# A change to a kernel

A Trainium2 kernel in raw Bass. Each change is traced through the code before it is run; then its result is given, and at the end why.

## The inputs

From the reference program:

~~~python
kernel_name = 'mk_gnn_preln_d1_gnn_r32_3cd6ac'
~~~

The reference program's inputs, by name, type and shape:

~~~text
x: float32 [50000, 512]
src: int32 [25000]
dst: int32 [25000]
edge_attr_20: float32 [25000, 20]
edge_attr_3: float32 [25000, 3]
edge_weight: float32 [25000]
L0_gnn_W_in2f_s: float32 [128, 128]
L0_gnn_W_in2f_v: float32 [128, 128]
L0_gnn_Wf1: float32 [20, 128]
L0_gnn_bf1: float32 [128]
L0_gnn_Wf2: float32 [128, 768]
L0_gnn_bf2: float32 [768]
L0_gnn_W1_s: float32 [256, 128]
L0_gnn_W1_v: float32 [256, 128]
L0_gnn_W2_s: float32 [128, 128]
L0_gnn_W2_v: float32 [128, 128]
~~~

## The kernel

This version passes the check below. Parts that the changes do not touch are left out, as marked.

~~~python
import math
from contextlib import ExitStack
import concourse.bass as bass
from concourse import mybir
F32 = mybir.dt.float32
I32 = mybir.dt.int32
BF16 = mybir.dt.bfloat16
ALU = mybir.AluOpType
ACT = mybir.ActivationFunctionType
P = 128
N_NODES = 50000
N_EDGES = 25000
D = 512
C = 128
N_RBF = 20
EPS = 1e-5
LOG2 = math.log(2.0)
Y0 = 1.0 / math.sqrt(4.0 * math.pi)
Y1_SCALE = math.sqrt(3.0 / (4.0 * math.pi))
RANK_TILES = -(-N_EDGES // P)
CHUNK = 7
N_CHUNKS = RANK_TILES // CHUNK
UNROLL = 4
UNITS = (4, 3)
LAG = 4
DIGIT = 256
HIGHS = N_NODES // DIGIT + 1
ACT_HIGHS = (1, 3, 5)
HIGH_SLOTS = 3
PAD_KEY = HIGHS * DIGIT - 1
ATTR = 4 + N_RBF
REC = 32
W_NODE, W_SOURCE, W_WEIGHT, W_VEC, W_RBF = 0, 1, 2, 3, 6
GROUP = 4
REAL = P - 1
N_GROUPS = -(-N_EDGES // (GROUP * REAL))
SORTED = RANK_TILES * P
PAD_ROWS = 11
N_ROWS = 1 + SORTED + PAD_ROWS * P
SKIP = 65536.0
SLOTS = 4
assert RANK_TILES % CHUNK == 0 and N_CHUNKS % UNROLL == 0 and N_GROUPS % SLOTS == 2
assert N_ROWS > GROUP * REAL * (N_GROUPS + 2) + 1
COPY_CHUNKS = 100
COPY_FIRST = 22
COPY_PER_CHUNK = 3
def at_least(eng, sem, value):
    if not (isinstance(value, int) and value <= 0):
        eng.wait_ge(sem, value)
def wait_apart(eng, sem, value, passed):
    eng.wait_ge(sem, value)
    eng.sem_inc(passed, 1)
def gnn_kernel(nc, x, src_cols, src_rows, dst_cols, attrs, w_in_s, w_in_v, wf1, bf1, wf2, bf2,
               w1_s, w1_v, w2_s, w2_v, out):
    table = nc.dram_tensor("records_by_node", [N_ROWS, REC], F32, kind="Internal").ap()
    ctx = ExitStack()
    with ctx:
        def sb(name, shape, dt=F32):
            return ctx.enter_context(nc.sbuf_tensor(name, shape, dt))
        def sem(name):
            return ctx.enter_context(nc.semaphore(name))
        ident = sb("ident", [P, P])
        ones_m = sb("ones_m", [P, P])
        after = sb("after", [P, P])
        before = sb("before", [P, UNITS[0] * P])
# ... lines 66 to 73 left out
        def part(room, start, *dims, dt=F32):
            per = 2 if dt == BF16 else 1
            flat = room[:, start:start + math.prod(dims) // per]
            if dt != F32:
                flat = flat.bitcast(dt)
            if len(dims) == 1:
                return flat
            names = "abcd"[:len(dims)]
            return flat.rearrange(f"p ({' '.join(names)}) -> p {' '.join(names)}", **dict(zip(names, dims)))
        TILE_KEYS = CHUNK * P
# ... lines 84 to 88 left out
        count, upto, base = (part(y_room, n * 2 * DIGIT, 2, DIGIT) for n in range(3))
# ... lines 90 to 101 left out
        row_total = sb("row_total", [P, 2])
        row_base = sb("row_base", [P, 2])
        looked = sb("looked", [P, 2, CHUNK])
        same = sb("same", [P, 2, CHUNK])
        place = sb("place", [P, CHUNK])
        place_i = sb("place_i", [P, UNROLL, CHUNK], I32)
        recs = sb("recs", [P, UNROLL, CHUNK, REC])
        padrec = sb("padrec", [P, PAD_ROWS, REC])
        wraw = sb("wraw", [P, 8, C])
        wf2_raw = sb("wf2_raw", [P, 4 * C])
        w_t = sb("w_t", [P, 2, C])
        wf1_sb = sb("wf1_sb", [N_RBF, C])
        bf1_sb = sb("bf1_sb", [P, 1])
        bf2_sb = sb("bf2_sb", [P, 4])
        wf2_sb = sb("wf2_sb", [P, 4, C])
        w_a, w_b, m_a, m_b, u_c, u_d, w2_sb = (
            sb(n, [P, C]) for n in ("w_a", "w_b", "m_a", "m_b", "u_c", "u_d", "w2_sb"))
        rec = sb("rec", [P, SLOTS, GROUP, REC + 1])
        scat_i = sb("scat_i", [P, SLOTS, GROUP], I32)
        xg = sb("xg", [P, SLOTS, GROUP, D])
        xs = sb("xs", [P, SLOTS, GROUP, D])
        stats = sb("stats", [P, GROUP, 6])
        mv = sb("mv", [P, GROUP, 2])
        sq = sb("sq", [P, GROUP, 3])
        sq_sum = sb("sq_sum", [P, GROUP])
        idx_f = sb("idx_f", [P, 3, GROUP])
        minus_mean = sb("minus_mean", [P, GROUP])
        var = sb("var", [P, 8])
        rsq = sb("rsq", [P, 2, 8])
        newt = sb("newt", [P, 4, 8])
        scale = sb("scale", [P, 2, GROUP])
        unit = sb("unit", [P, SLOTS, GROUP, 3])
        gsum = sb("gsum", [P, 2, 3, GROUP, C])
        sel = sb("sel", [P, 2, GROUP, P])
        ft_sb = sb("ft_sb", [N_RBF, GROUP * P])
        fa = sb("fa", [P, 3, GROUP * P])
        fr = sb("fr", [P, GROUP * P])
        sp_t = sb("sp_t", [P, GROUP * P])
        sp_m = sb("sp_m", [P, GROUP * P])
        h_t = sb("h_t", [P, 5, GROUP * P])
        w_sb = sb("w_sb", [P, 4, GROUP * P])
        zq = sb("zq", [P, 2, C])
        s_sb = sb("s_sb", [P, GROUP, C])
        ba = sb("ba", [P, 3, GROUP * P])
        br = sb("br", [P, GROUP * P])
        ssp_t = sb("ssp_t", [P, GROUP * P])
        psum = [ctx.enter_context(nc.psum_tensor(f"bank{i}", [P, 512], F32)) for i in range(8)]
        FB = psum[0:4]
        b_sq, b_z, b_seg, b_s = psum[4:8]
        counts_ps, off_ps, look_ps = psum[0], psum[1], psum[2:6]
        S = {}
        for n in """keys_in iotas consts digits_made dig_made onehots_free onehots_made counts_upper counts_split
                    totals_made offsets_made base_made counts_moved onehot_t_made looked_up look_free high_far_made high_made high_t_far high_t_made
                    same_made hist_step place_summed places_made pads_made pads_out
                    weights_in weights_t weights_tc weights_u weights_made copied
                    idx_made squares rsq_made newton scale_made unit_made
                    stats_made mv_made mean_made var_made h_made g_first g_part pre_made
                    keyb_ready ft_ready h1_ready t_ready j_ready w_ready sq_ready z_ready seg_ready st_ready s2_ready
                    ft_copied h1_read f_exp f_ln t_copied w_copied sq_copied s_copied st_read b_exp b_ln
                    sel_made sel_done sp_done prod_done y_made v_added ssp_done s_added zeroed pool_passed dve_passed carried carry_start f_abs b_abs ys_made hirow_made""".split():
            S[n] = sem(n)
        chunk_keys = [sem(f"chunk_keys{h}") for h in range(2)]
        chunk_recs = [sem(f"chunk_recs{h}") for h in range(UNROLL)]
        chunk_out = [sem(f"chunk_out{h}") for h in range(UNROLL)]
        rec_in = [sem(f"rec_in{k}") for k in range(SLOTS)]
        xg_in = [sem(f"xg_in{k}") for k in range(SLOTS)]
        xs_in = [sem(f"xs_in{k}") for k in range(SLOTS)]
        rows_out = [sem(f"rows_out{k}") for k in range(SLOTS)]
        SORT_LOOPS = N_CHUNKS // UNROLL
        N_LOOPS = N_GROUPS // SLOTS
        def steps(eng, step, first):
            for s in range(first, SLOTS):
                step(s, s // SLOTS, s % SLOTS)
            with eng.Fori(1, N_LOOPS) as i:
                for k in range(SLOTS):
                    step(SLOTS * i + k, i, k)
            for s in range(SLOTS * N_LOOPS, N_GROUPS):
                step(s, N_LOOPS, s % SLOTS)
        def loads(i, k, ahead, per):
            return per * 16 * (i + (k + ahead) // SLOTS + 1)
        block = ctx.enter_context(nc.Block())
        @block.sync
        def _(sp):
            sp.dma_start(key_i[:], src_cols).then_inc(S["keys_in"], 16)
            sp.dma_start(dst_i[:], dst_cols).then_inc(S["keys_in"], 16)
            for n, w in enumerate((w_in_s, w_in_v, w1_s[0:2 * C:2, :], w1_s[1:2 * C:2, :],
                                   w1_v[0:2 * C:2, :], w1_v[1:2 * C:2, :], w2_s, w2_v)):
                sp.dma_start(wraw[:, n, :], w).then_inc(S["weights_in"], 16)
            sp.dma_start(wf2_raw[:], wf2[:, 0:4 * C]).then_inc(S["weights_in"], 16)
            sp.dma_start(wf1_sb[:], wf1).then_inc(S["weights_in"], 16)
            sp.dma_start(bf1_sb[:], bf1.rearrange("(c a) -> c a", a=1)).then_inc(S["weights_in"], 16)
            for v in range(2):
                sp.dma_start(bf2_sb[:, 2 * v:2 * v + 2],
                             bf2[2 * C * v:2 * C * (v + 1)].rearrange("(c a) -> c a", a=2)).then_inc(S["weights_in"], 16)
            rows = src_rows.rearrange("(a n) -> a n", a=1)
            attr = attrs.rearrange("p (t w) -> p t w", w=ATTR)
            sp.wait_ge(S["consts"], 2)
            def load_keys(c, h):
                sp.dma_start(keyrow[:, h, :], rows[:, bass.ds(c * TILE_KEYS, TILE_KEYS)].to_broadcast([P, TILE_KEYS])).then_inc(chunk_keys[h], 16)
            def load_recs(c, hh):
                sp.dma_start(recs[:, hh, :, 2:2 + ATTR], attr[:, bass.ds(c * CHUNK, CHUNK), :]).then_inc(chunk_recs[hh], 16)
            for hh in range(UNROLL):
                if hh < 2:
# ... lines 205 to 209 left out
            def copy(c):
                sp.dma_start(o5[bass.ds(c * per, per), :], x5[bass.ds(c * per, per), :]).then_inc(S["copied"], 16)
            for c in range(COPY_FIRST):
                copy(c)
            def next_chunk(c, i, hh):
                sp.wait_ge(S["same_made"], (c - 1) * CHUNK + 2)
                load_keys(c, hh % 2)
                if not isinstance(i, int):
                    sp.wait_ge(chunk_out[hh], i * (16 * CHUNK))
                    load_recs(c, hh)
                for n in range(COPY_PER_CHUNK):
                    copy(c * COPY_PER_CHUNK + (COPY_FIRST + n - 2 * COPY_PER_CHUNK))
            for c in range(2, UNROLL):
                next_chunk(c, 0, c)
            with sp.Fori(1, SORT_LOOPS) as i:
                for hh in range(UNROLL):
                    next_chunk(UNROLL * i + hh, i, hh)
            for c in range(COPY_FIRST + (N_CHUNKS - 2) * COPY_PER_CHUNK, COPY_CHUNKS):
                copy(c)
            sp.wait_ge(S["pads_made"], 3)
            sp.dma_start(table[0:1, :], padrec[0:1, 0, :]).then_inc(S["pads_out"], 16)
            sp.dma_start(table[1 + SORTED:N_ROWS, :].rearrange("(p a) w -> p a w", a=PAD_ROWS), padrec[:]).then_inc(S["pads_out"], 16)
            sp.wait_ge(S["pads_out"], 32)
            for hh in range(UNROLL):
                sp.wait_ge(chunk_out[hh], 16 * CHUNK * SORT_LOOPS)
            def load_rec(g, slot):
                src = bass.AP(table.tensor, g * (GROUP * REAL * REC), [[REC, P], [REAL * REC, GROUP], [1, REC + 1]])
                sp.dma_start(rec[:, slot, :, :], src).then_inc(rec_in[slot], 16)
            for g in range(SLOTS):
                load_rec(g, g)
            with sp.Fori(0, N_LOOPS) as i:
                for k in range(SLOTS):
                    s = SLOTS * i + k
                    sp.wait_ge(S["sel_done"], s + 1)
                    sp.wait_ge(S["ft_ready"], s + 1)
                    sp.wait_ge(S["scale_made"], 2 * s + 2)
                    load_rec(s + SLOTS, k)
            for k in range(SLOTS):
                sp.wait_ge(rows_out[k], 16 * GROUP * len(range(k, N_GROUPS, SLOTS)))
            for k in range(2):
                sp.wait_ge(rec_in[(N_GROUPS + k) % SLOTS], 16 * (N_LOOPS + 1))
        @block.gpsimd
        def _(g):
            pool = nc.gpsimd
            pool.iota(iota_f[:], [[1, DIGIT]], base=0, channel_multiplier=0, allow_small_or_imprecise_dtypes=True).then_inc(S["iotas"], 1)
            pool.iota(iota_p[:], [[P, 2]], base=0, channel_multiplier=1, allow_small_or_imprecise_dtypes=True).then_inc(S["iotas"], 1)
            pool.memset(ones_m[:], 1.0).then_inc(S["consts"], 1)
            pool.memset(recs[:], 0.0).then_inc(S["consts"], 1)
            pool.memset(zeros_b[:], 0.0).then_inc(S["consts"], 1)
            g.wait_ge(S["consts"], 3)
            for m, sign, op in ((ident[:], 1, ALU.is_equal), (after[:], -1, ALU.is_gt), (before[:, (UNITS[0] - 1) * P:UNITS[0] * P], 1, ALU.is_gt)):
                pool.affine_select(out=m, in_=ones_m[:], compare_op=op, fill=0.0, base=0,
                                   pattern=[[-sign, P]], channel_multiplier=sign).then_inc(S["consts"], 1)
            pool.memset(before[:, 0:(UNITS[0] - 1) * P], 1.0).then_inc(S["consts"], 1)
            pool.memset(padrec[:], 1.0).then_inc(S["pads_made"], 1)
            g.wait_ge(S["pads_made"], 1)
            pool.memset(padrec[:, :, W_NODE], float(PAD_KEY)).then_inc(S["pads_made"], 1)
            pool.memset(padrec[:, :, W_SOURCE].bitcast(I32), 0).then_inc(S["pads_made"], 1)
            pool.memset(xs[:], 0.0).then_inc(S["zeroed"], 1)
            pool.memset(var[:], 1.0).then_inc(S["zeroed"], 1)
            last_row = g.to_reg(N_ROWS - 1)
            last_node = g.to_reg(N_NODES - 1)
            with g.Fori(0, SORT_LOOPS) as i:
                for hh in range(UNROLL):
                    c = UNROLL * i + hh
                    g.wait_ge(S["places_made"], c + 1)
                    g.sem_inc(S["pool_passed"], 1)
                    for j in range(CHUNK):
                        pool.indirect_dma_start(table, bass.IndirectOffsetOnAxis(ap=place_i[:, hh, j:j + 1], axis=0),
                                                recs[:, hh, j, :], None, bounds_check=last_row, oob_is_err=False).then_inc(chunk_out[hh], 16)
            def rows(b, slot):
                g.wait_ge(S["s_added"], b + 1)
                g.wait_ge(S["copied"], 16 * COPY_CHUNKS)
                g.sem_inc(S["pool_passed"], 1)
                for j in range(GROUP):
                    pool.indirect_dma_start(out, bass.IndirectOffsetOnAxis(ap=scat_i[:, slot, j:j + 1], axis=0),
                                            xs[:, slot, j, :], None, bounds_check=last_node, oob_is_err=False).then_inc(rows_out[slot], 16)
            def step(s, i, k):
                q = (k + 3) % SLOTS
                n = s + 3
                if n < N_GROUPS + 1 if isinstance(n, int) else True:
                    g.wait_ge(rec_in[q], loads(i, k, 3, 1))
                    at_least(g, S["t_ready"], 5 * s)
                    g.sem_inc(S["pool_passed"], 1)
# ... lines 294 to 296 left out
                                                bounds_check=last_node, oob_is_err=False).then_inc(xg_in[q], 16)
                    vec = rec[:, q, :, W_VEC:W_VEC + 3]
                    at_least(g, S["rsq_made"], 2 * n)
                    pool.tensor_tensor(sq[:], vec, vec, ALU.mult).then_inc(S["squares"], 1)
                    g.wait_ge(S["squares"], 3 * n + 1)
                    pool.tensor_tensor(sq_sum[:], sq[:, :, 0], sq[:, :, 1], ALU.add).then_inc(S["squares"], 1)
                    g.wait_ge(S["squares"], 3 * n + 2)
                    at_least(g, S["newton"], 4 * n)
                    pool.tensor_tensor(var[:, 4:8], sq_sum[:], sq[:, :, 2], ALU.add).then_inc(S["squares"], 1)
                if not isinstance(s, int) or s >= 1:
                    rows(s - 1, (k - 1) % SLOTS)
                p = s + 2
                if not isinstance(p, int) or 0 <= p < N_GROUPS:
                    z = (k + 2) % SLOTS
                    at_least(g, rows_out[z], loads(i, k, -2, GROUP))
                    at_least(g, S["idx_made"], 5 * p + 5)
                    g.sem_inc(S["pool_passed"], 1)
                    for j in range(GROUP):
                        pool.indirect_dma_start(xs[:, z, j, :], None, x,
                                                bass.IndirectOffsetOnAxis(ap=scat_i[:, z, j:j + 1], axis=0),
                                                bounds_check=last_node, oob_is_err=False).then_inc(xs_in[z], 16)
                if not isinstance(n, int) or n < N_GROUPS + 1:
                    at_least(g, rows_out[q], loads(i, k, -1, GROUP))
                    node, following = rec[:, q, :, W_NODE], rec[:, q, :, REC]
                    pool.tensor_tensor(idx_f[:, 0, :], following, node, ALU.subtract).then_inc(S["idx_made"], 1)
                    wait_apart(g, S["idx_made"], 5 * n + 1, S["pool_passed"])
                    pool.tensor_scalar(idx_f[:, 1, :], idx_f[:, 0, :], 1.0, -SKIP, ALU.min, ALU.mult).then_inc(S["idx_made"], 1)
                    g.wait_ge(S["idx_made"], 5 * n + 2)
                    pool.tensor_tensor(idx_f[:, 2, :], idx_f[:, 1, :], node, ALU.add).then_inc(S["idx_made"], 1)
                    wait_apart(g, S["idx_made"], 5 * n + 3, S["pool_passed"])
                    pool.tensor_scalar(scat_i[:, q, :], idx_f[:, 2, :], SKIP, None, ALU.add).then_inc(S["idx_made"], 1)
                    wait_apart(g, S["idx_made"], 5 * n + 4, S["pool_passed"])
                    pool.memset(scat_i[0:1, q, :], int(SKIP)).then_inc(S["idx_made"], 1)
                if not isinstance(p, int) or p < N_GROUPS:
                    g.wait_ge(S["rsq_made"], 2 * n + 2)
                    pool.tensor_tensor(newt[:, 0, :], rsq[:, 1, :], rsq[:, 1, :], ALU.mult).then_inc(S["newton"], 1)
                    g.wait_ge(S["newton"], 4 * n + 1)
                    pool.tensor_tensor(newt[:, 1, :], newt[:, 0, :], var[:], ALU.mult).then_inc(S["newton"], 1)
                    wait_apart(g, S["newton"], 4 * n + 2, S["pool_passed"])
                    pool.tensor_scalar(newt[:, 2, :], newt[:, 1, :], -0.5, 1.5, ALU.mult, ALU.add).then_inc(S["newton"], 1)
                    g.wait_ge(S["newton"], 4 * n + 3)
                    at_least(g, S["unit_made"], n)
                    pool.tensor_tensor(newt[:, 3, :], newt[:, 2, :], rsq[:, 1, :], ALU.mult).then_inc(S["newton"], 1)
                    g.wait_ge(S["newton"], 4 * n + 4)
                    at_least(g, S["y_made"], 4 * s)
                    pool.tensor_tensor(unit[:, q, :, :], rec[:, q, :, W_VEC:W_VEC + 3],
                                       newt[:, 3, 4:8].rearrange("p (g a) -> p g a", a=1).to_broadcast([P, GROUP, 3]),
                                       ALU.mult).then_inc(S["unit_made"], 1)
                    if not isinstance(p, int) or p >= 0:
                        z = (k + 2) % SLOTS
                        at_least(g, S["sel_done"], s + 1)
                        pool.tensor_tensor(scale[:, k % 2, :], newt[:, 3, 0:4], rec[:, z, :, W_WEIGHT], ALU.mult).then_inc(S["scale_made"], 1)
                        wait_apart(g, S["scale_made"], 2 * p + 1, S["pool_passed"])
                        pool.memset(scale[0:1, k % 2, :], 1.0).then_inc(S["scale_made"], 1)
            g.wait_ge(S["zeroed"], 2)
            steps(g, step, -3)
            rows(N_GROUPS - 1, (N_GROUPS - 1) % SLOTS)
            g.wait_ge(xg_in[N_GROUPS % SLOTS], 16 * GROUP * (N_LOOPS + 1))
        @block.scalar
        def _(a):
            act = nc.scalar.activation
            root = 1.0 / math.sqrt(C)
            mix = 1.0 / math.sqrt(2 * C)
            nc.scalar.preload_act_table_set("natural_log_exp_and_others")
            a.sem_inc(S["high_made"], HIGH_SLOTS)
            def highs(tiles, slots, hh, n, free=None):
                for m, (j, slot) in enumerate(zip(tiles, slots)):
                    a.wait_ge(S["high_made"], n + m + 1)
                    act(high_far[:, slot, :], iota_b[:, 0:HIGHS], ACT.Abs, bias=dig[:, hh, 3, j:j + 1]).then_inc(S["high_far_made"], 1)
                for m, (j, slot) in enumerate(zip(tiles, slots)):
                    if free is not None:
                        a.wait_ge(S["onehots_free"], free + j + 1)
                    a.wait_ge(S["high_far_made"], n + m + 1)
                    act(onehot[:, j, 0, 0:HIGHS], high_far[:, slot, :], ACT.Relu, scale=-1.0, bias=1.0).then_inc(S["high_made"], 1)
            with a.Fori(0, SORT_LOOPS) as i:
                for hh in range(UNROLL):
                    c = UNROLL * i + hh
                    a.wait_ge(S["dig_made"], c + 1)
                    highs(ACT_HIGHS, range(HIGH_SLOTS), hh, c * len(ACT_HIGHS), free=c * CHUNK)
            a.wait_ge(S["weights_in"], 16 * 13)
            a.wait_ge(S["weights_t"], 1)
            act(w_t[:], b_sq[:, 0:2 * C].rearrange("p (a c) -> p a c", a=2), ACT.Copy).then_inc(S["weights_tc"], 1)
            for n, (dst, src, factor) in enumerate((
                    (w_a, wraw[:, 0, :], root), (w_b, wraw[:, 1, :], root),
                    (m_a, wraw[:, 2, :], mix * Y0), (m_b, wraw[:, 3, :], mix * Y1_SCALE / math.sqrt(3.0)),
                    (w2_sb, wraw[:, 6, :], root))):
                act(dst[:], src, ACT.Copy, scale=factor).then_inc(S["weights_made"], 1)
            for v in range(2):
                for b in range(2):
                    cols = wf2_raw[:, 2 * C * v:2 * C * (v + 1)].rearrange("p (c a) -> p a c", a=2)[:, b, :]
                    act(wf2_sb[:, 2 * v + b, :], cols, ACT.Copy).then_inc(S["weights_made"], 1)
            a.wait_ge(S["weights_u"], 1)
            act(u_c[:], b_z[:, 0:C], ACT.Copy, scale=mix * root * Y1_SCALE).then_inc(S["weights_made"], 1)
            act(u_d[:], b_z[:, C:2 * C], ACT.Copy, scale=mix * root * Y0).then_inc(S["weights_made"], 1)
            def upper_counts(c, e):
                a.wait_ge(S["counts_moved"], 2 * c + e + 1)
                a.wait_ge(S["looked_up"], c * CHUNK + (UNITS[0] - UNITS[1] if e == 0 else UNITS[0]))
                act(counts_sb[:, e, 0, :, :], counts_ps[:].rearrange("p (a b) -> p a b", a=2), ACT.Copy).then_inc(S["counts_upper"], 1)
            def chunks(i, first=False):
                for hh in range(UNROLL):
# ... lines 397 to 406 left out
                    at_least(a, S["high_t_made"], c)
                    act(high_far_t[:], hirow, ACT.Abs, bias=minus_p[:]).then_inc(S["high_t_far"], 1)
                    if not (first and hh == 0):
                        a.wait_ge(S["counts_moved"], 2 * c + 1)
                    highs((4, 5), (0, 1), hh, n + 4)
                    a.wait_ge(S["high_t_far"], c + 1)
                    act(onehot_t[:, h, 0, :], high_far_t[:], ACT.Relu, scale=-1.0, bias=1.0).then_inc(S["high_t_made"], 1)
                    upper_counts(c, 1)
                    highs((6,), (2,), hh, n + 6)
# ... lines 416 to 418 left out
            def t_copy(f, i):
                a.wait_ge(S["t_ready"], 5 * f + i + 1)
                at_least(a, S["j_ready"], 5 * f)
                act(h_t[:, i, :], FB[(3 + i) % 4][:], ACT.Copy).then_inc(S["t_copied"], 1)
            def w_copy(f, i):
                bank, bias = ((0, 0), (1, 2), (3, 1), (1, 3))[i]
                a.wait_ge(S["w_ready"], 4 * f + i + 1)
                at_least(a, S["prod_done"], 6 * f)
                act(w_sb[:, i, :], FB[bank][:], ACT.Identity, bias=bf2_sb[:, bias:bias + 1]).then_inc(S["w_copied"], 1)
            def sq_copy(b, k, j):
                a.wait_ge(S["sq_ready"], 4 * b + j + 1)
                act(y[:, k % 2, j, 0:C], b_sq[:, 0:C], ACT.Copy).then_inc(S["ys_made"], 1)
                act(zq[:, j % 2, :], b_sq[:, C:2 * C], ACT.Copy).then_inc(S["sq_copied"], 1)
            def s_copy(b, j):
                a.wait_ge(S["seg_ready"], 4 * b + j + 1)
                at_least(a, S["st_ready"], b)
                act(s_sb[:, j, :], b_seg[:, 0:C], ACT.Copy).then_inc(S["s_copied"], 1)
            def carry(t, par, j):
                a.wait_ge(S["v_added"], t + 1)
                a.wait_ge(S["y_made"], t + 2)
                a.wait_ge(S["ys_made"], t + 2)
                act(y[0:1, par, j, :], b_seg[0:1, :], ACT.Copy).then_inc(S["carried"], 1)
            def normalise(p, z, tiles):
                a.wait_ge(S["mean_made"], p + 1)
                for j in tiles:
                    act(xg[:, z, j, :], xg[:, z, j, :], ACT.Relu, bias=minus_mean[:, j:j + 1]).then_inc(S["h_made"], 1)
            def step(s, i, k):
                b, f, n = s, s + 1, s + 3
                prep, early = (not isinstance(s, int) or 0 <= s + 2 < N_GROUPS), (not isinstance(s, int) or s + 3 < N_GROUPS)
                z = (k + 2) % SLOTS
                known = isinstance(s, int)
                back, front, pre = (not known or s >= 0), (not known or 0 <= s + 1 < N_GROUPS), (not known or s + 2 < N_GROUPS)
                if front:
                    a.wait_ge(S["ft_ready"], f + 1)
                    at_least(a, S["h1_ready"], f)
                    act(ft_sb[:], FB[1][0:N_RBF, :], ACT.Copy).then_inc(S["ft_copied"], 1)
                if front:
                    a.wait_ge(S["h1_ready"], f + 1)
                    at_least(a, S["f_exp"], f)
                    act(fa[:, 0, :], FB[2][:], ACT.Abs, bias=bf1_sb[:]).then_inc(S["f_abs"], 1)
                if back:
                    sq_copy(b, k, 0)
                if front:
                    at_least(a, S["sp_done"], f)
                    act(fr[:], FB[2][:], ACT.Relu, bias=bf1_sb[:]).then_inc(S["h1_read"], 1)
                    a.wait_ge(S["f_abs"], f + 1)
                    at_least(a, S["f_ln"], f)
                    act(fa[:, 1, :], fa[:, 0, :], ACT.Exp, scale=-1.0).then_inc(S["f_exp"], 1)
                if back:
                    sq_copy(b, k, 1)
                    carry(4 * b - 1, k % 2, 0)
                if front:
                    a.wait_ge(S["f_exp"], f + 1)
                    act(fa[:, 2, :], fa[:, 1, :], ACT.Ln, bias=1.0).then_inc(S["f_ln"], 1)
                    t_copy(f, 0)
                if back:
# ... lines 475 to 496 left out
                if pre:
                    at_least(a, S["var_made"], s + 3)
                    a.wait_ge(S["squares"], 3 * n + 3)
                    at_least(a, S["rsq_made"], 2 * n)
                    act(rsq[:, 0, :], var[:], ACT.Ln).then_inc(S["rsq_made"], 1)
                    a.wait_ge(S["rsq_made"], 2 * n + 1)
                    at_least(a, S["newton"], 4 * n)
                    act(rsq[:, 1, :], rsq[:, 0, :], ACT.Exp, scale=-0.5).then_inc(S["rsq_made"], 1)
                if front:
                    w_copy(f, 1)
# ... lines 507 to 511 left out
                if back:
                    s_copy(b, 3)
                    a.wait_ge(S["st_ready"], b + 1)
                    at_least(a, S["b_exp"], b)
                    act(ba[:, 0, :], b_s[:], ACT.Abs).then_inc(S["b_abs"], 1)
                    at_least(a, S["ssp_done"], b)
                    act(br[:], b_s[:], ACT.Relu).then_inc(S["st_read"], 1)
                if front:
                    w_copy(f, 3)
                if back:
                    a.wait_ge(S["b_abs"], b + 1)
                    at_least(a, S["b_ln"], b)
                    act(ba[:, 1, :], ba[:, 0, :], ACT.Exp, scale=-1.0).then_inc(S["b_exp"], 1)
                    a.wait_ge(S["b_exp"], b + 1)
                    act(ba[:, 2, :], ba[:, 1, :], ACT.Ln, bias=1.0).then_inc(S["b_ln"], 1)
# ... lines 527 to 532 left out
        def _(pe):
            mm, tr = nc.tensor.matmul, nc.tensor.transpose
            def add_counts(slot):
                for c in range(2):
                    rows = min(HIGHS - P * c, P)
                    m = mm(counts_ps[0:rows, DIGIT * c:DIGIT * (c + 1)], onehot[:, slot, 0, P * c:P * c + rows], onehot[:, slot, 1, :],
                           start=False, stop=False, skip_group_check=True)
                return m
# ... lines 541 to 559 left out
            mm(off_ps[:, 1:2], after[:], row_total[:, 1:2], start=True, stop=False)
            mm(off_ps[:, 1:2], ones_m[:], row_total[:, 0:1], start=False, stop=True).then_inc(S["offsets_made"], 1)
            pe.wait_ge(S["base_made"], 1)
            mm(counts_ps[:], ident[:], base.rearrange("p a b -> p (a b)"), start=True, stop=False, skip_group_check=True).then_inc(S["counts_moved"], 1)
            with pe.Fori(0, SORT_LOOPS) as i:
                for hh in range(UNROLL):
                    for e, start in enumerate((0, UNITS[0])):
                        tiles = range(start, start + UNITS[e])
                        pe.wait_ge(S["counts_split"], 2 * (UNROLL * i + hh) + e + 1)
                        for j in tiles:
                            pe.wait_ge(S["onehots_made"], RANK_TILES + (UNROLL * i + hh) * CHUNK + j + 1)
                            pe.wait_ge(S["high_made"], N_CHUNKS * len(ACT_HIGHS) + (UNROLL * i + hh) * CHUNK + j + HIGH_SLOTS + 1)
                            m = add_counts(j)
                        m.then_inc(S["counts_moved"], 1)
# ... lines 574 to 585 left out
            def scalars_out(b):
                pe.wait_ge(S["ssp_done"], b + 1)
                pe.wait_ge(S["st_read"], b + 1)
                for j in range(GROUP):
                    m = mm(b_s[:, tile[j]], ssp_t[:, tile[j]], w2_sb[:], start=True, stop=True)
                m.then_inc(S["s2_ready"], 1)
            def step(s, i, k):
# ... lines 593 to 597 left out
                def t_item(n):
                    bank = FB[(3 + n) % 4]
                    for j in range(GROUP):
                        if n == 4:
                            src = gsum[:, fp, 2, j, :]
                        elif n == 0:
                            src = xg[:, q, j, 0:C]
                        else:
                            src = xg[:, q, j, C:D].rearrange("p (c i) -> p i c", i=3)[:, n - 1, :]
                        m = tr(bank[:, tile[j]], src, ident[:])
                    m.then_inc(S["t_ready"], 1)
                def w_item(n):
                    bank, col = ((0, 0), (1, 2), (3, 1), (1, 3))[n]
                    mm(FB[bank][:], wf2_sb[:, col, :], sp_t[:], start=True, stop=True).then_inc(S["w_ready"], 1)
                def j_item(bank, w, n):
                    mm(FB[bank][:], w[:], h_t[:, n, :], start=True, stop=True).then_inc(S["j_ready"], 1)
                def scalar_messages(j):
                    at_least(pe, S["sq_copied"], 4 * b + j)
                    mm(b_sq[:, 0:C], prod[:, bp, 0, tile[j]], m_a[:], start=True, stop=False)
                    mm(b_sq[:, 0:C], prod[:, bp, 2, tile[j]], m_b[:], start=False, stop=True)
                    mm(b_sq[:, C:2 * C], prod[:, bp, 1, tile[j]], u_c[:], start=True, stop=True).then_inc(S["sq_ready"], 1)
                def vector_messages(j):
                    at_least(pe, S["y_made"], 4 * b + j)
                    for c in range(3):
                        m = mm(b_z[:, c * C:(c + 1) * C], prod[:, bp, 3 + c, tile[j]], u_d[:], start=True, stop=True)
                    m.then_inc(S["z_ready"], 1)
                def segment(j):
                    pe.wait_ge(S["y_made"], 4 * b + j + 1)
                    pe.wait_ge(S["carried"], 4 * b + j + 1)
                    mm(b_seg[:], sel[:, bp, j, :], y[:, bp, j, :], start=True, stop=True).then_inc(S["seg_ready"], 1)
                if front:
                    pe.wait_ge(rec_in[q], loads(i, k, 1, 1))
                    at_least(pe, S["w_copied"], 4 * f)
                    for j in range(GROUP):
                        m = tr(FB[1][0:N_RBF, tile[j]], rec[:, q, j, W_RBF:W_RBF + N_RBF], ident[:])
                    m.then_inc(S["ft_ready"], 1)
                if not known or s >= 1:
                    scalars_out(b - 1)
                if front:
                    pe.wait_ge(S["ft_copied"], f + 1)
                    at_least(pe, S["prod_done"], 6 * f - 2)
                    mm(FB[2][:], wf1_sb[:], ft_sb[:], start=True, stop=True).then_inc(S["h1_ready"], 1)
                    at_least(pe, S["prod_done"], 6 * f)
                    for j in range(GROUP):
                        m = tr(FB[0][:, tile[j]], rec[:, q, j, W_NODE:W_NODE + 1].to_broadcast([P, P]), ident[:])
                    m.then_inc(S["keyb_ready"], 1)
                if back:
                    pe.wait_ge(S["prod_done"], 6 * b + 6)
                    scalar_messages(0)
                    vector_messages(0)
                    scalar_messages(1)
                if front:
                    pe.wait_ge(S["pre_made"], 4 * f + 4)
                    t_item(0)
# ... lines 652 to 655 left out
                if front:
                    pe.wait_ge(S["sel_made"], 4 * f + 4)
                    t_item(1)
                    pe.wait_ge(S["ft_copied"], f + 1)
                    t_item(2)
                if back:
# ... lines 662 to 694 left out
                        m = tr(b_s[:, tile[j]], s_sb[:, j, :], ident[:])
                    m.then_inc(S["st_ready"], 1)
                if front:
                    pe.wait_ge(S["w_copied"], 4 * f + 2)
                    w_item(3)
                    pe.wait_ge(S["prod_done"], 6 * f + 2)
                    j_item(2, w_b, 1)
                    pe.wait_ge(S["w_copied"], 4 * f + 3)
                    j_item(3, w_b, 2)
                    pe.wait_ge(S["prod_done"], 6 * f + 3)
                    j_item(0, w_b, 3)
            pe.wait_ge(S["weights_made"], 11)
            mm(b_seg[:, 0:DIGIT], zeros_b[:, 0:P], zeros_b[:], start=True, stop=True)
            mm(b_seg[:, DIGIT:2 * DIGIT], zeros_b[:, 0:P], zeros_b[:], start=True, stop=True).then_inc(S["carry_start"], 1)
            steps(pe, step, -1)
            scalars_out(N_GROUPS - 1)
        @block.vector
        def _(d):
            v = nc.vector
            d.sem_inc(S["look_free"], len(look_ps))
            d.sem_inc(S["same_made"], 2)
            d.wait_ge(S["keys_in"], 32)
            v.tensor_single_scalar(digit_i[:, 0, :], key_i[:], 8, ALU.arith_shift_right).then_inc(S["digits_made"], 1)
            v.tensor_single_scalar(digit_i[:, 1, :], key_i[:], DIGIT - 1, ALU.bitwise_and).then_inc(S["digits_made"], 1)
            d.wait_ge(S["iotas"], 2)
# ... lines 720 to 722 left out
            v.tensor_copy(digits[:, 0:2, 0:RANK_TILES], digit_i[:]).then_inc(S["digits_made"], 1)
            v.tensor_scalar(minus_p[:], iota_p[:, 0:1], -1.0, None, ALU.mult).then_inc(S["digits_made"], 1)
            d.wait_ge(S["digits_made"], 5)
            v.tensor_scalar(digits[:, 3, 0:RANK_TILES], digits[:, 0, 0:RANK_TILES], -1.0, None, ALU.mult).then_inc(S["digits_made"], 1)
            d.wait_ge(S["digits_made"], 7)
            v.tensor_copy(digits[:, :, RANK_TILES:RANK_TILES + CHUNK], digits[:, :, 0:CHUNK]).then_inc(S["digits_made"], 1)
            v.tensor_copy(dig[:, 0, :, :], digits[:, :, 0:CHUNK]).then_inc(S["dig_made"], 1)
            d.wait_ge(S["digits_made"], 8)
            def next_digits(c, hh):
                v.tensor_copy(dig[:, (hh + 1) % UNROLL, :, :], digits[:, :, bass.ds((c + 1) * CHUNK, CHUNK)]).then_inc(S["dig_made"], 1)
            def onehots(hh, j, high):
                if high:
                    v.tensor_scalar(onehot[:, j, 0, 0:HIGHS], iota_b[:, 0:HIGHS], dig[:, hh, 0, j:j + 1], None, ALU.is_equal)
                v.tensor_scalar(onehot[:, j, 1, :], iota_b[:], dig[:, hh, 1, j:j + 1], None, ALU.is_equal).then_inc(S["onehots_made"], 1)
            with d.Fori(0, SORT_LOOPS) as i:
                for hh in range(UNROLL):
# ... lines 739 to 744 left out
            d.wait_ge(S["onehots_free"], RANK_TILES + CHUNK)
            v.tensor_copy(count.rearrange("p a b -> p (a b)"), counts_ps[:]).then_inc(S["hist_step"], 1)
            d.wait_ge(S["hist_step"], 1)
            d.wait_ge(S["consts"], 7)
            for c in range(2):
                v.tensor_tensor_scan(upto[:, c, :], before[:, 0:DIGIT], count[:, c, :], 0.0, ALU.mult, ALU.add).then_inc(S["hist_step"], 1)
            d.wait_ge(S["hist_step"], 3)
            v.tensor_copy(row_total[:], upto[:, :, DIGIT - 1]).then_inc(S["totals_made"], 1)
            d.wait_ge(S["totals_made"], 1)
            v.tensor_tensor(upto, upto, count, ALU.subtract).then_inc(S["hist_step"], 1)
            d.wait_ge(S["offsets_made"], 1)
            v.tensor_scalar(row_base[:], off_ps[:, 0:2], 1.0, None, ALU.add).then_inc(S["hist_step"], 1)
            d.wait_ge(S["hist_step"], 5)
            for c in range(2):
                m = v.tensor_scalar(base[:, c, :], upto[:, c, :], row_base[:, c:c + 1], None, ALU.add)
            m.then_inc(S["base_made"], 1)
            def look(bank, slot, hh, j, t):
                d.wait_ge(S["looked_up"], t + 1 + UNITS[0])
                d.wait_ge(S["look_free"], t - 2 + len(look_ps) + 1)
                v.scalar_tensor_tensor(out=junk_look[:, slot, :], in0=iota_f[:], scalar=dig[:, hh, 1, j:j + 1],
                                       in1=look_ps[bank][:, 0:DIGIT], op0=ALU.is_equal, op1=ALU.mult,
                                       accum_out=looked[:, hh % 2, j:j + 1]).then_inc(S["look_free"], 1)
            def places(c, hh):
                h = hh % 2
                d.wait_ge(S["look_free"], (c + 1) * CHUNK + len(look_ps))
                v.tensor_tensor(place[:], looked[:, h, :], same[:, h, :], ALU.add).then_inc(S["place_summed"], 1)
                d.wait_ge(S["place_summed"], c + 1)
                v.tensor_copy(place_i[:, hh, :], place[:]).then_inc(S["places_made"], 1)
# ... lines 773 to 813 left out
            def add_scalars(b, slot):
                d.wait_ge(S["s2_ready"], b + 1)
                v.tensor_tensor(xs[:, slot, :, 0:C], b_s[:].rearrange("p (g c) -> p g c", g=GROUP), xs[:, slot, :, 0:C], ALU.add).then_inc(S["s_added"], 1)
# ... lines 817 to 824 left out
                def combine(j):
                    d.wait_ge(S["z_ready"], 4 * b + j + 1)
                    d.wait_ge(S["sq_copied"], 4 * b + j + 1)
                    for c in range(3):
                        m = v.scalar_tensor_tensor(out=y[:, bp, j, (c + 1) * C:(c + 2) * C], in0=zq[:, j % 2, :], scalar=unit[:, k, j, c:c + 1],
                                                   in1=b_z[:, c * C:(c + 1) * C], op0=ALU.mult, op1=ALU.add)
                    m.then_inc(S["y_made"], 1)
                def add_vectors(j):
                    if j == 0:
                        d.wait_ge(xs_in[k], loads(i, k, 0, GROUP))
                    d.wait_ge(S["s_copied"], 4 * b + j + 1)
                    xv = xs[:, k, j, C:D].rearrange("p (c i) -> p i c", i=3)
                    v.tensor_tensor(xv, b_seg[:, C:D].rearrange("p (i c) -> p i c", i=3), xv, ALU.add).then_inc(S["v_added"], 1)
                def product(n, bank, w):
                    v.tensor_tensor(prod[:, fp, n, :], FB[bank][:], w_sb[:, w, :], ALU.mult).then_inc(S["prod_done"], 1)
                def projected(c):
                    for j in range(GROUP):
                        if c == 2:
                            d.wait_ge(S["g_part"], 4 * p + j + 1)
                        v.scalar_tensor_tensor(out=gsum[:, bp, c, j, :], in0=hv[j][:, c, :], scalar=unit[:, z, j, c:c + 1],
                                               in1=gsum[:, bp, c - 1, j, :], op0=ALU.mult, op1=ALU.add).then_inc(S["pre_made"] if c == 2 else S["g_part"], 1)
                def statistics(tiles):
                    for j in tiles:
                        v.bn_stats(stats[:, j, :], xg[:, (k + 3) % SLOTS, j, :]).then_inc(S["stats_made"], 1)
                def next_product(n, bank, w):
                    d.wait_ge(S["j_ready"], 5 * f + (1, 1, 2, 3, 4, 5)[n])
                    if n < 4:
                        d.wait_ge(S["w_copied"], 4 * f + n + 1)
                    product(n, bank, w)
                def selection(tiles):
                    for j in tiles:
                        v.tensor_scalar(sel[:, fp, j, :], FB[0][:, j * P:(j + 1) * P], rec[:, q, j, W_NODE:W_NODE + 1],
                                        scale[:, fp, j:j + 1], ALU.is_equal, ALU.mult).then_inc(S["sel_made"], 1)
# ... lines 858 to 931 left out
_OUTS = [((N_NODES, D), "float32")]
def kernel(**inputs):
# ... lines 934 to 949 left out
    for name, value in given.items():
        value = _np.ascontiguousarray(value)
        arrays[f"in_{name}_dram"] = value
        args.append(nc.dram_tensor(f"in_{name}_dram", value.shape, _mybir.dt.from_np(value.dtype), kind="ExternalInput").ap())
    for i, (shape, dtype) in enumerate(_OUTS):
        dt = _mybir.dt.from_np(_np.dtype(dtype))
        args.append(nc.dram_tensor(f"out_{i}_dram", shape, dt, kind="ExternalOutput").ap())
# ... lines 957 to 960 left out
~~~

## The check

Each version is built for the chip and then run in the instruction-level simulator with its race detector on. The run must end, and the outputs must be finite and agree with the reference within bounds. A version can fail by a data race, a semaphore race, a deadlock, NaN or inf, wrong values, a read of memory that it has not written, or a refusal by the build. The simulator fills memory that was never written with NaN and refuses most reads of bytes that still belong to an earlier tile.

## Change 1, to the kernel above

~~~diff
--- before.py
+++ after.py
@@ -37,6 +37,9 @@
 SORTED = RANK_TILES * P
 PAD_ROWS = 11
 N_ROWS = 1 + SORTED + PAD_ROWS * P
+X_PARTS = (0, 0, 0, 1, 1, 2)
+W_PARTS = (0, 1, 2, 0, 1, 0)
+K_RBF = len(X_PARTS) * N_RBF
 SKIP = 65536.0
 SLOTS = 4
 assert RANK_TILES % CHUNK == 0 and N_CHUNKS % UNROLL == 0 and N_GROUPS % SLOTS == 2
@@ -111,6 +114,12 @@
         wf2_raw = sb("wf2_raw", [P, 4 * C])
         w_t = sb("w_t", [P, 2, C])
         wf1_sb = sb("wf1_sb", [N_RBF, C])
+        wf1_rest = sb("wf1_rest", [N_RBF, C])
+        wf1_parts = sb("wf1_parts", [N_RBF, 3, C], BF16)
+        wf1_b = sb("wf1_b", [K_RBF, C], BF16)
+        ident_b = sb("ident_b", [P, P], BF16)
+        rbf = sb("rbf", [P, 2, GROUP, len(X_PARTS), N_RBF], BF16)
+        rbf_rest = sb("rbf_rest", [P, GROUP, N_RBF])
         bf1_sb = sb("bf1_sb", [P, 1])
         bf2_sb = sb("bf2_sb", [P, 4])
         wf2_sb = sb("wf2_sb", [P, 4, C])
@@ -133,7 +142,7 @@
         unit = sb("unit", [P, SLOTS, GROUP, 3])
         gsum = sb("gsum", [P, 2, 3, GROUP, C])
         sel = sb("sel", [P, 2, GROUP, P])
-        ft_sb = sb("ft_sb", [N_RBF, GROUP * P])
+        ft_sb = sb("ft_sb", [K_RBF, GROUP * P], BF16)
         fa = sb("fa", [P, 3, GROUP * P])
         fr = sb("fr", [P, GROUP * P])
         sp_t = sb("sp_t", [P, GROUP * P])
@@ -148,12 +157,13 @@
         psum = [ctx.enter_context(nc.psum_tensor(f"bank{i}", [P, 512], F32)) for i in range(8)]
         FB = psum[0:4]
         b_sq, b_z, b_seg, b_s = psum[4:8]
+        ft_ps = FB[1][0:K_RBF, 0:GROUP * P // 2].bitcast(BF16)
         counts_ps, off_ps, look_ps = psum[0], psum[1], psum[2:6]
         S = {}
         for n in """keys_in iotas consts digits_made dig_made onehots_free onehots_made counts_upper counts_split
                     totals_made offsets_made base_made counts_moved onehot_t_made looked_up look_free high_far_made high_made high_t_far high_t_made
                     same_made hist_step place_summed places_made pads_made pads_out
-                    weights_in weights_t weights_tc weights_u weights_made copied
+                    weights_in filter_parts filter_in rbf_parts weights_t weights_tc weights_u weights_made copied
                     idx_made squares rsq_made newton scale_made unit_made
                     stats_made mv_made mean_made var_made h_made g_first g_part pre_made
                     keyb_ready ft_ready h1_ready t_ready j_ready w_ready sq_ready z_ready seg_ready st_ready s2_ready
@@ -226,6 +236,9 @@
                     next_chunk(UNROLL * i + hh, i, hh)
             for c in range(COPY_FIRST + (N_CHUNKS - 2) * COPY_PER_CHUNK, COPY_CHUNKS):
                 copy(c)
+            sp.wait_ge(S["filter_parts"], 5)
+            for n, w in enumerate(W_PARTS):
+                sp.dma_start(wf1_b[n * N_RBF:(n + 1) * N_RBF, :], wf1_parts[:, w, :]).then_inc(S["filter_in"], 16)
             sp.wait_ge(S["pads_made"], 3)
             sp.dma_start(table[0:1, :], padrec[0:1, 0, :]).then_inc(S["pads_out"], 16)
             sp.dma_start(table[1 + SORTED:N_ROWS, :].rearrange("(p a) w -> p a w", a=PAD_ROWS), padrec[:]).then_inc(S["pads_out"], 16)
@@ -241,7 +254,7 @@
                 for k in range(SLOTS):
                     s = SLOTS * i + k
                     sp.wait_ge(S["sel_done"], s + 1)
-                    sp.wait_ge(S["ft_ready"], s + 1)
+                    sp.wait_ge(S["rbf_parts"], 6 * s + 6)
                     sp.wait_ge(S["scale_made"], 2 * s + 2)
                     load_rec(s + SLOTS, k)
             for k in range(SLOTS):
@@ -267,6 +280,19 @@
             pool.memset(padrec[:, :, W_SOURCE].bitcast(I32), 0).then_inc(S["pads_made"], 1)
             pool.memset(xs[:], 0.0).then_inc(S["zeroed"], 1)
             pool.memset(var[:], 1.0).then_inc(S["zeroed"], 1)
+            pool.tensor_copy(ident_b[:], ident[:]).then_inc(S["zeroed"], 1)
+            def split(parts, rest, whole, made, done):
+                pool.tensor_scalar(parts[0], whole, 1.0, None, ALU.mult).then_inc(made, 1)
+                g.wait_ge(made, done + 1)
+                pool.tensor_tensor(rest, whole, parts[0], ALU.subtract).then_inc(made, 1)
+                wait_apart(g, made, done + 2, S["pool_passed"])
+                pool.tensor_scalar(parts[1], rest, 1.0, None, ALU.mult).then_inc(made, 1)
+                g.wait_ge(made, done + 3)
+                pool.tensor_tensor(parts[2], rest, parts[1], ALU.subtract).then_inc(made, 1)
+            g.wait_ge(S["weights_in"], 16 * 13)
+            split([wf1_parts[:, n, :] for n in range(3)], wf1_rest[:], wf1_sb[:], S["filter_parts"], 0)
+            g.wait_ge(S["filter_parts"], 4)
+            g.sem_inc(S["filter_parts"], 1)
             last_row = g.to_reg(N_ROWS - 1)
             last_node = g.to_reg(N_NODES - 1)
             with g.Fori(0, SORT_LOOPS) as i:
@@ -306,6 +332,15 @@
                 if not isinstance(s, int) or s >= 1:
                     rows(s - 1, (k - 1) % SLOTS)
                 p = s + 2
+                if not isinstance(p, int) or 0 <= p < N_GROUPS:
+                    at_least(g, S["ft_ready"], p - 1)
+                    g.sem_inc(S["pool_passed"], 1)
+                    parts = [rbf[:, k % 2, :, X_PARTS.index(n), :] for n in range(3)]
+                    split(parts, rbf_rest[:], rec[:, (k + 2) % SLOTS, :, W_RBF:W_RBF + N_RBF], S["rbf_parts"], 6 * p)
+                    for n in range(2):
+                        at, times = X_PARTS.index(n), X_PARTS.count(n) - 1
+                        pool.tensor_copy(rbf[:, k % 2, :, at + 1:at + 1 + times, :],
+                                         rbf[:, k % 2, :, at:at + 1, :].to_broadcast([P, GROUP, times, N_RBF])).then_inc(S["rbf_parts"], 1)
                 if not isinstance(p, int) or 0 <= p < N_GROUPS:
                     z = (k + 2) % SLOTS
                     at_least(g, rows_out[z], loads(i, k, -2, GROUP))
@@ -348,7 +383,7 @@
                         pool.tensor_tensor(scale[:, k % 2, :], newt[:, 3, 0:4], rec[:, z, :, W_WEIGHT], ALU.mult).then_inc(S["scale_made"], 1)
                         wait_apart(g, S["scale_made"], 2 * p + 1, S["pool_passed"])
                         pool.memset(scale[0:1, k % 2, :], 1.0).then_inc(S["scale_made"], 1)
-            g.wait_ge(S["zeroed"], 2)
+            g.wait_ge(S["zeroed"], 3)
             steps(g, step, -3)
             rows(N_GROUPS - 1, (N_GROUPS - 1) % SLOTS)
             g.wait_ge(xg_in[N_GROUPS % SLOTS], 16 * GROUP * (N_LOOPS + 1))
@@ -451,7 +486,7 @@
                 if front:
                     a.wait_ge(S["ft_ready"], f + 1)
                     at_least(a, S["h1_ready"], f)
-                    act(ft_sb[:], FB[1][0:N_RBF, :], ACT.Copy).then_inc(S["ft_copied"], 1)
+                    act(ft_sb[:], ft_ps, ACT.Copy).then_inc(S["ft_copied"], 1)
                 if front:
                     a.wait_ge(S["h1_ready"], f + 1)
                     at_least(a, S["f_exp"], f)
@@ -628,15 +663,16 @@
                 if front:
                     pe.wait_ge(rec_in[q], loads(i, k, 1, 1))
                     at_least(pe, S["w_copied"], 4 * f)
+                    pe.wait_ge(S["rbf_parts"], 6 * f + 6)
                     for j in range(GROUP):
-                        m = tr(FB[1][0:N_RBF, tile[j]], rec[:, q, j, W_RBF:W_RBF + N_RBF], ident[:])
+                        m = tr(ft_ps[:, tile[j]], rbf[:, fp, j, :, :].rearrange("p a b -> p (a b)"), ident_b[:])
                     m.then_inc(S["ft_ready"], 1)
                 if not known or s >= 1:
                     scalars_out(b - 1)
                 if front:
                     pe.wait_ge(S["ft_copied"], f + 1)
                     at_least(pe, S["prod_done"], 6 * f - 2)
-                    mm(FB[2][:], wf1_sb[:], ft_sb[:], start=True, stop=True).then_inc(S["h1_ready"], 1)
+                    mm(FB[2][:], wf1_b[:], ft_sb[:], start=True, stop=True).then_inc(S["h1_ready"], 1)
                     at_least(pe, S["prod_done"], 6 * f)
                     for j in range(GROUP):
                         m = tr(FB[0][:, tile[j]], rec[:, q, j, W_NODE:W_NODE + 1].to_broadcast([P, P]), ident[:])
@@ -704,6 +740,8 @@
                     pe.wait_ge(S["prod_done"], 6 * f + 3)
                     j_item(0, w_b, 3)
             pe.wait_ge(S["weights_made"], 11)
+            pe.wait_ge(S["filter_in"], 16 * len(W_PARTS))
+            pe.wait_ge(S["zeroed"], 3)
             mm(b_seg[:, 0:DIGIT], zeros_b[:, 0:P], zeros_b[:], start=True, stop=True)
             mm(b_seg[:, DIGIT:2 * DIGIT], zeros_b[:, 0:P], zeros_b[:], start=True, stop=True).then_inc(S["carry_start"], 1)
             steps(pe, step, -1)
~~~

### Trace

1. Hunks in order.
   - Constants `X_PARTS`, `W_PARTS`, `K_RBF` = 6*20 = 120.
   - SBUF: `wf1_rest`, `wf1_parts`, `wf1_b`, `ident_b`, `rbf` (two parities), `rbf_rest`; `ft_sb` becomes bf16 [120, 512].
   - `ft_ps`: a bf16 view of bank 1.
   - Semaphores `filter_parts`, `filter_in`, `rbf_parts`.
   - SP: six filter DMAs; the reload of `rec` waits on `rbf_parts` instead of `ft_ready`.
   - Pool: `ident_b` copy, `split`, filter split, per-group split and two copies, `zeroed` 3.
   - ACT: copy from `ft_ps`. PE: bf16 transposes, bf16 matmul, waits on `rbf_parts`, `filter_in`, `zeroed`.

2. Pairing. Slots of `rbf` hold x0,x0,x0,x1,x1,x2. `X_PARTS.index` gives 0, 3, 5, so `split` writes slots 0, 3, 5. The copies take slot 0 to slots 1:3 (times 2) and slot 3 to 4:5 (times 1), so all six are written. The rows of `wf1_b` hold w0,w1,w2,w0,w1,w0. The products are x0w0, x0w1, x0w2, x1w0, x1w1, x2w0; the dropped ones are about 2^-24 or smaller relative to the leading one. The contraction is 120 rows on both operands, and the sum goes to fp32 in bank 2. Values hold.

3. Filter start-up. `weights_in` receives 8+1+1+1+2 = 13 DMAs, so `g.wait_ge(S["weights_in"], 16 * 13)` is the full count, and SP issues them before it waits for anything from Pool. `split` counts 1, 2, 3, 4; the RAW reads are behind waits 1, 2, 3. `g.wait_ge(S["filter_parts"], 4)` precedes the sequencer increment to 5, so SP's wait for 5 follows all writes of `wf1_parts`. Six DMAs write partitions 0:20 up to 100:120 of `wf1_b`; PE waits 96 before `steps`. Every byte of `wf1_b` is written first.

4. `ident_b` copy. Does `pool.tensor_copy(ident_b[:], ident[:])` read `ident` without a wait on `consts` 4? No direct wait is printed. Between them stand the `padrec` memset and `g.wait_ge(S["pads_made"], 1)`. The Trainium skill (GPSIMD Engine Reference) states that an instruction completes only when all eight cores are done, and each core starts its share of an instruction after finishing its share of the previous one. Completion of the memset therefore covers the earlier `affine_select`. The wait closes it. The copy is the third `zeroed` increment, and PE waits for 3 before its first new transpose.

5. Per-group counts. For group p the increments run 6p+1 to 6p+6: four in `split`, two copies. p=0 runs at s=-2, ending at 6; p=1 at s=-1, ending at 12; p=20 ends at 126; p=49 at s=47 ends at 300. N_GROUPS is 50, the Fori runs s=4..47, and the tail s=48, 49 gives p=50, 51, which are excluded. PE at f waits 6f+6, the full set.

6. RAW and WAR inside Pool. `rest` reads parts[0] behind 6p+1; parts[1] reads `rest` behind 6p+2; parts[2] reads both behind 6p+3. The copies read parts[0] and parts[1], both already waited. No Pool wait stands directly behind the copies, but nothing there reads them. Next group: `rbf_rest` is rewritten behind 6(p+1)+1, which needs the earlier group's fourth increment too. Closed.

7. `rbf` parity against PE. Pool writes `k % 2` for p=s+2, which is p's parity. PE reads `rbf[:, fp, ...]`; the definition of `fp` is left out, but `scale` is written at the same `k % 2` for p and read at `scale[:, fp, ...]` for f, which fits f's parity. The overwrite of p-2 waits `ft_ready` >= p-1, the count after f=p-2. For p=0 and 1 the value is -1 and 0 and no wait is needed; p=2 waits 1; p=49 waits 48. Closed.

8. Reading `rec`. At step s Pool reads slot (k+2)%4 for p; its `rec_in` was waited for at step s-1 as n. At p=0 that is s=-3, slot 0. SP reloads group s's slot only after `rbf_parts` 6s+6, so both reads of `whole` are done. PE no longer reads the rbf columns. Does dropping `ft_ready` expose PE's `rec_in` wait or the `W_NODE` transpose? `sel_done` s+1 remains; the printed `selection` reads bank 0, which PE fills after its `rec_in` wait and the transposes. The increment of `sel_done` is in left-out lines, though Pool's overwrite of `scale` uses it as the end of selection. Closed on that reading.

9. Deadlock. Pool step s first runs `rows(s - 1)`, waiting `s_added` s, which needs `scalars_out(s-1)` in PE step s. PE step s first needs `rbf_parts` for f=s+1, made in Pool step s-1. It exists by then. Pool's new wait `ft_ready` s+1 is PE step s-1, needing Pool step s-2. At s=-1, PE's f=0 needs p=0 from Pool s=-2, whose preceding waits are on loads. At s=1, `rows(0)` needs PE f=2, made at Pool s=0. Filter: SP waits `filter_parts` after the sort copies, while Pool made it before the scatters. No cycle.

10. PSUM and operand legality. `FB[1][0:120, 0:256].bitcast(BF16)` is [120, 512], 1024 bytes within one bank. Each transpose takes [128, 120] bf16 with a bf16 identity and writes bf16 of the same dtype, 128 columns at a 256-byte offset: even, aligned pairs, as the Trainium skill (PSUM) requires for 2-byte transposes. Nothing accumulates there; `w_item(1)` reuses bank 1 with `start=True`. ACT reads bf16 from PSUM, allowed at element alignment. `w_copied` 4f still guards the overwrite. The matmul has both operands bf16, 120 partitions.

11. `ft_sb` is overwritten only after `h1_ready` f and consumed after `ft_copied` f+1. The later `ft_copied` wait before `t_item(2)` keeps its meaning.

12. Pool operands: all in SBUF, at most three free dimensions, [P, 4, 2, 20] with a step-0 dimension as source only. Mixed fp32 and bf16 inputs compute in fp32; the Trainium skill gives no prohibition on mixing them, which leaves a small build doubt. `rec` covers all 128 partitions, and rbf columns come from `attrs` or the pad value 1.0, so no NaN enters.

13. Space: additions are 512+768+256+256+1920+320 = 4032 bytes, less 1024 from `ft_sb`: 3008 net. Some allocations are left out, so the total cannot be formed. Three semaphores more is a small addition.

14. Weighing. No certain fault stands. The riskiest new access is the `ident_b` read of `ident`, closed by the `pads_made` wait after a later Pool instruction; next is the `rec` reload, closed by `sp.wait_ge(S["rbf_parts"], 6 * s + 6)` with `sel_done`. Residual doubts are the mixed-dtype subtract and the unseen space. The forecast is that the version should pass.

Verdict before the run: it passes the check (chance of passing: 85 in 100).

### Result

The version failed with a data race.

~~~text
RaceCondition: Single-core race (core 0)
READ(idx_f) without proper synchronization with prior op WRITE(idx_f) which is Pool instruction #284, but this READ is only synchronized with Pool instructions through #276.
Prior Instruction I-629 :  PL TensorTensor out=[dt.float32@idx_f_set:[[12, 128], [1, 4]]] in=[dt.float32@rec_set+296:[[528, 128], [33, 4]], dt.float32@rec_set+264:[[528, 128], [33, 4]]] op=AluOpType.subtract  update:S[idx_made]++1
Current Instruction I-632 :  PL TensorScalarPtr out=[dt.float32@idx_f_set+4:[[12, 128], [1, 4]]] in=[dt.float32@idx_f_set:[[12, 128], [1, 4]], 1, -65536] op0=AluOpType.min reverse0=False op1=AluOpType.mult reverse1=False apply_transpose=False is_tensor_scalar_addr=False is_scalar_tensor_tensor=False is_tensor_tensor_scan=False negate_second_output=False  update:S[idx_made]++1
~~~

## Trying a fix

The message says that the `min` instruction reads `idx_f` while Pool's subtract, #284, is unsynchronised. Both lines stand in Pool's `step`, where `n = s + 3`. The change puts `for n in range(2):` between that assignment and them, in the same function, so the loop leaves `n` at 1. At s=-2 the true value is 1 too. From s=-1, where it should be 2, `wait_apart(g, S["idx_made"], 5 * n + 1, S["pool_passed"])` asks for 6 instead of 11, and ten increments already stand. The wait orders nothing. Coverage through #276 likely comes from the split's wait for 6p+3. Every later wait that uses `n` is wrong too: the waits on `idx_made`, `rsq_made`, `newton` and `unit_made`. A repair must keep `n` through the step; renaming the loop variable mends all of them at once. The comprehension's `n` has its own scope, and no other printed loop added to a step rebinds it.

~~~diff
--- before.py
+++ after.py
@@ -338,6 +338,6 @@
                     parts = [rbf[:, k % 2, :, X_PARTS.index(n), :] for n in range(3)]
                     split(parts, rbf_rest[:], rec[:, (k + 2) % SLOTS, :, W_RBF:W_RBF + N_RBF], S["rbf_parts"], 6 * p)
-                    for n in range(2):
-                        at, times = X_PARTS.index(n), X_PARTS.count(n) - 1
+                    for m in range(2):
+                        at, times = X_PARTS.index(m), X_PARTS.count(m) - 1
                         pool.tensor_copy(rbf[:, k % 2, :, at + 1:at + 1 + times, :],
                                          rbf[:, k % 2, :, at:at + 1, :].to_broadcast([P, GROUP, times, N_RBF])).then_inc(S["rbf_parts"], 1)
~~~

With `n` kept at s + 3, the wait before the `min` asks for 5(s+3)+1, which counts the subtract just issued, and the `newton`, `rsq_made` and `unit_made` waits regain their values. `m` is unused elsewhere in Pool's `step`, and no count or space changes. The run stopped in the first groups, so the steady state is untried: the bf16 transposes into bank 1, the `rec` reload and the accuracy could still hide a second fault. Their counts close on paper, so passing is likely. Chance of passing: 87 in 100.

The patched version passed the check.

The run confirms the cause. Renaming the loop variable gives every wait its value of `n = s + 3` back, with no order added and no part of the change given up, so the patch cures the fault. The bf16 split, the transposes into bank 1 and the `rec` reload passed with it; the patched version was not run on a chip. The printed code shows no second place to mend.

## Why change 1 failed

Python has no block scope: a `for` statement binds its variable in the enclosing function, while a comprehension's variable stays its own. The name in a wait value is read when the builder's line runs, so a rebound name yields a valid wait for an old count. Before the change nothing printed in Pool's `step` rebound `n`.

A chip could be harmed too. `g.wait_ge(S["rsq_made"], 2 * n + 2)` asks for 4 instead of 6 at s=-1, and stays at 4 later in the loop, so Pool may read `rsq` before ScalarE has written it. The engines are ordered only by semaphores. That consequence was not run.

The trace in hindsight. Step 14 fails: a certain fault stood, and it was at neither of the two accesses named there as riskiest. Step 5's counts of `rbf_parts` hold, since they depend on `p`. Step 6 is true of the new instructions, but it checked only those. No step reread the unchanged waits below the insertion: `5 * n + 1`, `2 * n + 2`, `4 * n + 1`, `at_least(g, S["unit_made"], n)`. Substituting s=-1 in the first gives 6, where the subtract is the 11th `idx_made` increment.

Step 9 is also wrong in details. Pool's step does not first run `rows(s - 1)`; the `rec_in` wait and `at_least(g, S["t_ready"], 5 * s)` come before it. The waits that precede Pool's s=-2 split are not only on loads: at s=-3 Pool also waits for `rsq_made` 2, which ScalarE increments. The patched version's pass bears out its conclusion that there is no cycle. The counts in steps 7 and 13 recount correctly.

To carry over. When a block is inserted into a Python function that builds instructions, list the names that it binds, by `for` statements or by assignments, and check whether later lines use the same names in wait values, slots or conditions. Evaluate those unchanged lines for at least two trips, since one trip can match by coincidence.
